# A change to a kernel

A Trainium2 kernel in Tile for eight cores. Each change is traced through the code before it is run; then its result is given, and at the end why.

## The reference

~~~python
import numpy as np
import jax
import jax.numpy as jnp
def _softmax(x, axis=-1):
    return jax.nn.softmax(x, axis=axis)
def _gelu(x):
    return jax.nn.gelu(x, approximate=True)
def _silu(x):
    return jax.nn.silu(x)
def _sigmoid(x):
    return jax.nn.sigmoid(x)
def _layernorm(x, axis=-1, eps=1e-5):
    m = jnp.mean(x, axis=axis, keepdims=True)
    v = jnp.var(x, axis=axis, keepdims=True)
    return (x - m) / jnp.sqrt(v + eps)
def _scatter_add(tgt, idx, src, axis=0):
    return tgt.at[idx].add(src)
def _segment_sum(src, seg, n):
    return jax.ops.segment_sum(src, seg, n)
kernel_name = 'mk_conv_seq_d2_conv_nchw128_168794'
def setup_float32(seed: int = 0):
    np.random.seed(seed)
    _w = jnp.asarray
    def _rec_inputs():
        import jax
        import jax.numpy as jnp
        _gk = jax.random.key(0)
        x = -0.0005207 + 1.001 * jax.random.normal(jax.random.fold_in(_gk, 1), (4, 128, 64, 64), jnp.float32)
        return x
    x = _rec_inputs()
    def _L0_conv_setup():
        import jax, jax.numpy as jnp
        import numpy as np
        key = jax.random.key(0)
        ks = jax.random.split(key, 9)
        B, C, IC, H, W = (4, 128, 64, 64, 64)
        s = 0.05
        return {'x': jax.random.normal(ks[0], (B, C, H, W), dtype=jnp.float32), 'g_w': jax.random.normal(ks[1], (IC, C), dtype=jnp.float32) * s, 'g_b': jax.random.normal(ks[2], (IC,), dtype=jnp.float32) * s, 'theta_w': jax.random.normal(ks[3], (IC, C), dtype=jnp.float32) * s, 'theta_b': jax.random.normal(ks[4], (IC,), dtype=jnp.float32) * s, 'phi_w': jax.random.normal(ks[5], (IC, C), dtype=jnp.float32) * s, 'phi_b': jax.random.normal(ks[6], (IC,), dtype=jnp.float32) * s, 'W_w': jax.random.normal(ks[7], (C, IC), dtype=jnp.float32) * s, 'W_b': jax.random.normal(ks[8], (C,), dtype=jnp.float32) * s}
    _L0_conv_all = _L0_conv_setup()
    _L0_conv_in = {k: v for k, v in _L0_conv_all.items() if k in ('g_w', 'g_b', 'theta_w', 'theta_b', 'phi_w', 'phi_b', 'W_w', 'W_b', )}
    del _L0_conv_all
    def _L1_conv_setup():
        import jax, jax.numpy as jnp
        import numpy as np
        B, C, H, W = (8, 128, 64, 64)
        key = jax.random.key(0)
        ks = jax.random.split(key, 7)
        s = 1.0 / np.sqrt(C)
        return {'x': jax.random.normal(ks[0], (B, C, H, W), dtype=jnp.float32), 'Wq': jax.random.normal(ks[1], (C, C), dtype=jnp.float32) * s, 'bq': jax.random.normal(ks[2], (C,), dtype=jnp.float32) * 0.01, 'Wk': jax.random.normal(ks[3], (C, C), dtype=jnp.float32) * s, 'bk': jax.random.normal(ks[4], (C,), dtype=jnp.float32) * 0.01, 'Wv': jax.random.normal(ks[5], (C, C), dtype=jnp.float32) * s, 'bv': jax.random.normal(ks[6], (C,), dtype=jnp.float32) * 0.01}
    _L1_conv_all = _L1_conv_setup()
    _L1_conv_in = {k: v for k, v in _L1_conv_all.items() if k in ('Wq', 'bq', 'Wk', 'bk', 'Wv', 'bv', )}
    del _L1_conv_all
    return {
        "x": x,
        "L0_conv_g_w": _L0_conv_in["g_w"],
        "L0_conv_g_b": _L0_conv_in["g_b"],
        "L0_conv_theta_w": _L0_conv_in["theta_w"],
        "L0_conv_theta_b": _L0_conv_in["theta_b"],
        "L0_conv_phi_w": _L0_conv_in["phi_w"],
        "L0_conv_phi_b": _L0_conv_in["phi_b"],
        "L0_conv_W_w": _L0_conv_in["W_w"],
        "L0_conv_W_b": _L0_conv_in["W_b"],
        "L1_conv_Wq": _L1_conv_in["Wq"],
        "L1_conv_bq": _L1_conv_in["bq"],
        "L1_conv_Wk": _L1_conv_in["Wk"],
        "L1_conv_bk": _L1_conv_in["bk"],
        "L1_conv_Wv": _L1_conv_in["Wv"],
        "L1_conv_bv": _L1_conv_in["bv"],
    }
def reference_float32(x, L0_conv_g_w, L0_conv_g_b, L0_conv_theta_w, L0_conv_theta_b, L0_conv_phi_w, L0_conv_phi_b, L0_conv_W_w, L0_conv_W_b, L1_conv_Wq, L1_conv_bq, L1_conv_Wk, L1_conv_bk, L1_conv_Wv, L1_conv_bv):
    import jax
    import jax.numpy as jnp
    def _L0_conv_ref(x, g_w, g_b, theta_w, theta_b, phi_w, phi_b, W_w, W_b):
        import jax, jax.numpy as jnp
        import numpy as np
        B, C, H, Wd = x.shape
        N = H * Wd
        xf = x.reshape(B, C, N)
        g_x = jnp.einsum('ic,bcn->bni', g_w, xf) + g_b
        theta_x = jnp.einsum('ic,bcn->bni', theta_w, xf) + theta_b
        phi_x = jnp.einsum('ic,bcn->bin', phi_w, xf) + phi_b[None, :, None]
        f = jnp.einsum('bni,bim->bnm', theta_x, phi_x)
        f_div_C = jax.nn.softmax(f, axis=-1)
        y = jnp.einsum('bnm,bmi->bni', f_div_C, g_x)
        y = y.transpose(0, 2, 1)
        W_y = jnp.einsum('ci,bin->bcn', W_w, y) + W_b[None, :, None]
        return (W_y + xf).reshape(B, C, H, Wd)
    def _L1_conv_ref(x, Wq, bq, Wk, bk, Wv, bv):
        import jax, jax.numpy as jnp
        import numpy as np
        B, C, H, W = (8, 128, 64, 64)
        b, c, h, w = x.shape
        n = h * w
        scale = 1.0 / jnp.sqrt(jnp.asarray(c, x.dtype))
        xf = x.reshape(b, c, n)
        q = jnp.einsum('oc,bcn->bno', Wq, xf) + bq
        k = jnp.einsum('oc,bcn->bcn', Wk, xf) + bk[None, :, None]
        v = jnp.einsum('oc,bcn->bno', Wv, xf) + bv
        attn = jax.nn.softmax(jnp.einsum('bnc,bcm->bnm', q, k) * scale, axis=-1)
        out = jnp.einsum('bnm,bmc->bnc', attn, v)
        return x + out.transpose(0, 2, 1).reshape(b, c, h, w)
    def _gn(v, G=32, eps=1e-5):
        B_, C_, H_, W_ = v.shape
        g = v.reshape(B_, G, C_ // G, H_, W_)
        m = jnp.mean(g, axis=(2, 3, 4), keepdims=True)
        s = jnp.var(g, axis=(2, 3, 4), keepdims=True)
        return ((g - m) / jnp.sqrt(s + eps)).reshape(v.shape)
    def _ln_c(v, eps=1e-6):
        m = jnp.mean(v, axis=1, keepdims=True)
        s = jnp.var(v, axis=1, keepdims=True)
        return (v - m) / jnp.sqrt(s + eps)
    def _ln_t(v, eps=1e-5):
        m = jnp.mean(v, axis=-1, keepdims=True)
        s = jnp.var(v, axis=-1, keepdims=True)
        return (v - m) / jnp.sqrt(s + eps)
    def _to_tokens(v):
        B_, C_, H_, W_ = v.shape
        return v.reshape(B_, C_, H_ * W_).transpose(0, 2, 1)
    def _from_tokens(t, like):
        B_, C_, H_, W_ = like.shape
        return t.transpose(0, 2, 1).reshape(B_, C_, H_, W_)
    x = _L0_conv_ref(x, L0_conv_g_w, L0_conv_g_b, L0_conv_theta_w, L0_conv_theta_b, L0_conv_phi_w, L0_conv_phi_b, L0_conv_W_w, L0_conv_W_b)
    x = _L1_conv_ref(x, L1_conv_Wq, L1_conv_bq, L1_conv_Wk, L1_conv_bk, L1_conv_Wv, L1_conv_bv)
    return x
_drawn_inputs = setup_float32
def setup_float32(seed=0):
    import zlib
    import numpy as np
    out = dict(_drawn_inputs(seed))
    spreads = {}
    factors = {'L0_conv_theta_b': 5.541,
     'L0_conv_phi_b': 64.0,
     'L1_conv_bq': 64.0,
     'L1_conv_bk': 64.0,
     'L1_conv_bv': 5.367}
    for name, (base, spread) in spreads.items():
        noise = np.random.default_rng([zlib.crc32(name.encode()), seed]).standard_normal(out[name].shape)
        drawn = base * np.exp(spread * noise) if base else spread * noise
        out[name] = jnp.asarray(drawn.astype(out[name].dtype))
    for name, factor in factors.items():
        out[name] = (out[name] * factor).astype(out[name].dtype)
    return out
def setup_inputs():
    return {k: jnp.asarray(v).astype(jnp.bfloat16) for k, v in setup_float32(0).items()}
def reference(**inputs):
    out = reference_float32(**{k: v.astype(jnp.float32) for k, v in inputs.items()})
    return jax.tree.map(lambda v: v.astype(jnp.bfloat16), out)
~~~

## The kernel

This version passes the check below.

~~~python
import concourse.bass as bass
import concourse.tile as tile
from concourse import mybir
from concourse.libnrt import (
    TRN2_NUM_CORES_PER_NODE,
    PhysicalAddress,
    get_dma_mask_from_physical,
    logical_to_physical_core_id,
)
import numpy as np
import ml_dtypes
BF = mybir.dt.bfloat16
F32 = mybir.dt.float32
ALU = mybir.AluOpType
ACTF = mybir.ActivationFunctionType
ET = mybir.EngineType
NODE = TRN2_NUM_CORES_PER_NODE
def input_shard_spec():
    return {}
def _same_map():
    a = [logical_to_physical_core_id(l, 0, trn_type="TRN2") for l in range(NODE)]
    b = [logical_to_physical_core_id(l, 1, trn_type="TRN2") for l in range(NODE)]
    return a == b
def _peer(arm, rank):
    lg = arm.logical - arm.logical % 8 + rank
    ph = logical_to_physical_core_id(lg, arm.node_id_4 & 1, trn_type="TRN2")
    pa = PhysicalAddress.from_phys(ph)
    return pa.rid, pa.pnc, get_dma_mask_from_physical(arm.pa.phys, ph)
def kernel(tc: tile.TileContext, ins: dict, outs: list) -> None:
    nc = tc.nc
    from contextlib import ExitStack
    with ExitStack() as st:
        _body(tc, nc, ins, outs[0], st)
def _body(tc, nc, ins, out, st):
    cst = st.enter_context(tc.sbuf_pool(name="cst", bufs=1))
    ppool = st.enter_context(tc.sbuf_pool(name="pp", bufs=6))
    wk = st.enter_context(tc.sbuf_pool(name="wk", bufs=2))
    ps_pool = st.enter_context(tc.psum_pool(name="ps", bufs=3))
    acc_pool = st.enter_context(tc.psum_pool(name="acc", bufs=1))
    def T(shape, dt, name):
        return cst.tile(shape, dt, name=name)
    idt = nc.inline_tensor(np.eye(128, dtype=ml_dtypes.bfloat16), name="idt")
    ident = T([128, 128], BF, "ident")
    wnat = T([128, 3, 128], BF, "wnat")
    wn0 = T([64, 3, 128], BF, "wn0")
    wwn = T([128, 128], BF, "wwn")
    warm = T([128, 512], BF, "warm")
    nc.vector.memset(warm[:], 1.0)
    nc.scalar.dma_start(out=ident[:], in_=idt[:, :])
    nc.sync.dma_start(out=wn0[:, 0, :], in_=ins["L0_conv_theta_w"][:, :])
    nc.scalar.dma_start(out=wn0[:, 1, :], in_=ins["L0_conv_phi_w"][:, :])
    pid = nc.sync.partition_id()
    xv = ins["x"].rearrange("b c (h y) w -> c b h (y w)", h=2)
    b_, h_ = pid // 2, pid % 2
    o_ = 1 - h_
    xo0 = T([128, 512], BF, "xo0")
    xoR = T([128, 3, 512], BF, "xoR")
    xtA = T([128, 4, 512], BF, "xtA")
    def ldx(dst, hh, a, n):
        nc.sync.dma_start(out=dst.rearrange("p (a b t) -> p a b t", a=1, b=1),
                          in_=xv[:, bass.ds(b_, 1), bass.ds(hh, 1), a:a + n])
    ldx(xo0[:], h_, 0, 512)
    ldx(xoR[:].rearrange("p a t -> p (a t)"), h_, 512, 1536)
    ldx(xtA[:].rearrange("p a t -> p (a t)"), o_, 0, 2048)
    xo = [xo0[:]] + [xoR[:, j, :] for j in range(3)]
    xs = xo + [xtA[:, j, :] for j in range(4)]
    thb = T([128, 1], BF, "thb")
    gb = T([128, 2], BF, "gb")
    wb = T([128, 1], BF, "wb")
    bq = T([128, 1], BF, "bq")
    bv = T([128, 1], BF, "bv")
    def col(name):
        return ins[name].rearrange("(p o) -> p o", o=1)
    nc.gpsimd.dma_start(out=thb[0:64, :], in_=col("L0_conv_theta_b"))
    nc.gpsimd.dma_start(out=thb[64:128, :], in_=col("L0_conv_theta_b"))
    nc.scalar.dma_start(out=wn0[:, 2, :], in_=ins["L0_conv_g_w"][:, :])
    g = [T([128, 4, 66], BF, f"g{j}") for j in range(8)]
    v = [T([128, 4, 130], BF, f"v{j}") for j in range(8)]
    for j in range(8):
        nc.gpsimd.memset(g[j][:, :, 64:66], 1.0)
    nc.gpsimd.memset(gb[:], 0.0)
    for j in range(8):
        nc.gpsimd.memset(v[j][:, :, 128:130], 1.0)
    nc.sync.dma_start(out=wwn[:, 0:64], in_=ins["L0_conv_W_w"][:, :])
    nc.sync.dma_start(out=wwn[:, 64:128], in_=ins["L0_conv_W_w"][:, :])
    nc.sync.dma_start(out=wnat[:, 0, :], in_=ins["L1_conv_Wq"][:, :])
    nc.sync.dma_start(out=wnat[:, 1, :], in_=ins["L1_conv_Wv"][:, :])
    nc.sync.dma_start(out=wnat[:, 2, :], in_=ins["L1_conv_Wk"][:, :])
    nc.sync.dma_start(out=gb[0:64, 0:1], in_=col("L0_conv_g_b"))
    nc.sync.dma_start(out=wb[:], in_=col("L0_conv_W_b"))
    nc.sync.dma_start(out=bq[:], in_=col("L1_conv_bq"))
    nc.sync.dma_start(out=bv[:], in_=col("L1_conv_bv"))
    ones = T([128, 2], BF, "ones")
    nc.vector.memset(ones[:], 1.0)
    NB = 8
    x1o = [T([128, 512], BF, f"x1o{j}") for j in range(4)]
    x1t = [T([128, 512], BF, f"x1t{j}") for j in range(4)]
    rbuf = [T([128, 8, 256], BF, f"rbuf{j}") for j in range(NB)]
    for j in range(NB):
        nc.gpsimd.memset(rbuf[j][:].rearrange("p a t -> p (a t)").bitcast(F32), 0.0)
    coll = st.enter_context(
        tc.collective(
            replica_groups=[list(range(8))],
            shared_outs=[t[:] for t in x1t + rbuf],
            sems=4 + NB,
        )
    )
    arms = NODE if _same_map() else 4 * NODE
    def bits(m):
        return bin(m).count("1")
    def send_x1(j):
        for arm in tc.SwitchCoreId([ET.Pool], n=arms):
            r = arm.logical % 8
            rid, pnc, mask = _peer(arm, r ^ 1)
            coll.remote_dma_fused([
                bass.RemoteDMATransfer(
                    dma_engine_mask=mask, srcs=[x1o[j][:]],
                    dsts=[bass.Dst(x1t[j][:], rid=rid, pnc=pnc, write_sem=coll.sems[j].sem)],
                )
            ])
            coll.wait_inc(coll.sems[j], bits(mask), acquire=[x1t[j][:]])
    def send_out(j):
        for arm in tc.SwitchCoreId([ET.Pool], n=arms):
            r = arm.logical % 8
            if r:
                rid, pnc, mask = _peer(arm, 0)
                coll.remote_dma_fused([
                    bass.RemoteDMATransfer(
                        dma_engine_mask=mask, srcs=[rbuf[j][:, 0, :]],
                        dsts=[bass.Dst(rbuf[j][:, r, :], rid=rid, pnc=pnc, write_sem=coll.sems[4 + j].sem)],
                    )
                ])
            else:
                me = arm.pa.phys
                lg0 = arm.logical
                tot = 0
                for o in range(1, 8):
                    po = logical_to_physical_core_id(lg0 + o, arm.node_id_4 & 1, trn_type="TRN2")
                    tot += bits(get_dma_mask_from_physical(po, me))
                coll.wait_inc(coll.sems[4 + j], tot, acquire=[rbuf[j][:]])
    def PS(name):
        return ps_pool.tile([128, 1024], F32, name="ps", tag="ps")
    def AB(k):
        return acc_pool.tile([128, 512], F32, name=f"acc{k}", tag=f"acc{k}")
    wT = T([128, 3, 128], BF, "wT")
    wT1 = T([128, 2, 128], BF, "wT1")
    wwT = T([128, 2, 128], BF, "wwT")
    wbt = T([128, 1], F32, "wbt")
    ksc = T([128, 1], F32, "ksc")
    bqf = T([128, 1], F32, "bqf")
    def warmup(n):
        p = AB(0)
        for k in range(n):
            nc.tensor.matmul(p[:], warm[:, 0:128], warm[:], start=True, stop=True)
    def prep0():
        warmup(9)
        pw = [ps_pool.tile([128, 16, 128], BF, name="pw", tag="ps") for _ in range(2)]
        for k in range(2):
            for d in range(2):
                nc.tensor.transpose(pw[k][:, 0, d * 64:d * 64 + 64], wn0[:, k, :], ident[0:64, 0:64])
        nc.vector.tensor_copy(wT[:, 0, :], pw[0][:, 0, :])
        nc.scalar.copy(wT[:, 1, :], pw[1][:, 0, :])
        warmup(2)
    def prep_g():
        pg = ps_pool.tile([128, 16, 128], BF, name="pg", tag="ps")
        nc.tensor.transpose(pg[:, 0, 0:64], wn0[:, 2, :], ident[0:64, 0:64])
        nc.vector.tensor_copy(wT[:, 2, 0:64], pg[:, 0, 0:64])
    def prep1():
        pw2 = ps_pool.tile([128, 16, 128], BF, name="pw2", tag="ps")
        for k in range(2):
            nc.tensor.transpose(pw2[:, k, :], wnat[:, k, :], ident[:])
        nc.tensor.transpose(pw2[:, 2, :], wwn[:], ident[:])
        nc.vector.memset(wwT[:], 0.0)
        nc.vector.tensor_copy(wT1[:], pw2[:, 0:2, :])
        nc.vector.tensor_copy(wwT[0:64, 0, :], pw2[0:64, 2, :])
        nc.vector.tensor_copy(wwT[64:128, 1, :], pw2[64:128, 2, :])
    def prep2():
        pw3 = PS("pw3")
        nc.tensor.matmul(pw3[:, 0:2], wwT[:, 0, :], gb[:], start=True, stop=False, skip_group_check=True)
        nc.tensor.matmul(pw3[:, 4:6], wnat[:, 2, :], ones[:], start=False, stop=True, skip_group_check=True)
        nc.vector.tensor_scalar(wbt[:], pw3[:, 0:1], wb[:], None, op0=ALU.add)
        nc.vector.tensor_scalar(ksc[:], pw3[:, 4:5], float(128.0 ** -0.5), None, op0=ALU.mult)
        nc.vector.tensor_copy(bqf[:], bq[:])
    th = [T([128, 512], BF, f"th{j}") for j in range(4)]
    ph = [T([128, 512], BF, f"ph{j}") for j in range(8)]
    q1 = [T([128, 512], BF, f"q1{j}") for j in range(4)]
    x1s = x1o + x1t
    def first():
        p = PS("p")
        nc.tensor.matmul(p[:, 0:512], wT[:, 0, :], xo[0], start=True, stop=True)
        nc.vector.tensor_scalar(th[0][:], p[:, 0:512], thb[:], None, op0=ALU.add)
        p = PS("p")
        nc.tensor.matmul(p[:, 0:512], wT[:, 1, :], xo[0], start=True, stop=True)
        nc.scalar.copy(ph[0][:], p[:, 0:512])
    def proj_theta(j):
        p = PS("p")
        nc.tensor.matmul(p[:, 0:512], wT[:, 0, :], xo[j], start=True, stop=True)
        nc.vector.tensor_scalar(th[j][:], p[:, 0:512], thb[:], None, op0=ALU.add)
    def proj_kv(j, phi=True):
        p = PS("p")
        if phi:
            nc.tensor.matmul(p[:, 0:512], wT[:, 1, :], xs[j], start=True, stop=True)
        for k in range(4):
            nc.tensor.matmul(p[:, 512 + 64 * k:576 + 64 * k], xs[j][:, k * 128:(k + 1) * 128],
                             wT[:, 2, 0:64], start=(k == 0), stop=(k == 3), skip_group_check=True)
        if phi:
            nc.vector.tensor_copy(ph[j][:], p[:, 0:512])
        nc.vector.tensor_copy(g[j][:, :, 0:64], p[:, 512:768].rearrange("p (k i) -> p k i", k=4))
    G = []
    seg_first, seg_last, seg_kind, bank = set(), set(), {}, {}
    l0n = [0] * 4
    def A(n, qb):
        for _ in range(n):
            G.append(("0", qb, l0n[qb]))
            l0n[qb] += 1
    nseg = {}
    seg_no = [0]
    def B(qq, *chs, start=True, end=True):
        for k, ch in enumerate(chs):
            i = len(G)
            G.append(("1", qq, ch))
            if k == 0 and start:
                seg_first.add(i)
                seg_no[0] += 1
            bank[i] = seg_no[0] % 2 if qq >= 6 or 3 in chs else 1
            if k == len(chs) - 1 and end:
                seg_last.add(i)
                seg_kind[i] = nseg.get(qq, 0)
                nseg[qq] = nseg.get(qq, 0) + 1
    for _ in range(4):
        A(2, 0); A(2, 1)
    A(8, 0); A(8, 1)
    A(2, 2); B(0, 0, 4); A(2, 2); B(1, 0, 4); A(2, 2); B(2, 0, 4, end=False); A(2, 2); B(2, 1, 5, start=False)
    A(2, 2); B(3, 0, 4, end=False); A(2, 2); B(3, 1, 5, start=False); A(4, 2)
    A(2, 3); B(0, 1, 5); A(2, 3); B(1, 1, 5); A(4, 3)
    B(4, 0, 4, end=False); A(2, 3); B(4, 1, 5, 2, 6, start=False); A(2, 3); B(0, 2, 6); A(2, 3)
    B(5, 0, 4, 1, 5, end=False); A(2, 3); B(5, 2, 6, start=False)
    B(1, 2, 6); B(2, 2, 6); B(3, 2, 6); B(6, 0, 4, 1, 5, 2, 6, 3, 7)
    for qq in range(6):
        B(qq, 3, 7)
    B(7, 0, 4, 1, 5, 2, 6, 3, 7)
    NG = len(G)
    assert NG == 128 and l0n == [16] * 4
    cover = {}
    for k in G:
        assert k not in cover
        cover[k] = 1
    e0 = [G.index(("0", qb, 15)) for qb in range(4)]
    pst, pt, acc = {}, {}, {}
    part = {}
    done = set()
    def S(i):
        L, qb, c = G[i]
        p = PS("p")
        pst[i] = p
        if L == "0":
            ch, half = divmod(c, 2)
            for t in range(2):
                k = half * 2 + t
                lo = 64 * t
                nc.tensor.matmul(p[:, t * 512:(t + 1) * 512], ph[ch][lo:lo + 64, k * 128:(k + 1) * 128],
                                 th[qb][lo:lo + 64, :], start=True, stop=True)
        else:
            assert ("q", qb // 2) in done, (i, G[i])
            qs = q1[qb // 2][:, (qb % 2) * 256:(qb % 2) * 256 + 256]
            for k in range(4):
                nc.tensor.matmul(p[:, k * 256:(k + 1) * 256], x1s[c][:, k * 128:(k + 1) * 128], qs,
                                 start=(k % 2 == 0), stop=(k % 2 == 1), skip_group_check=True)
    def EXP(i):
        pt[i] = ppool.tile([128, 1024], BF, name="pt", tag="pt")
        nc.scalar.activation(pt[i][:], pst.pop(i)[:], ACTF.Exp)
    def PV(i):
        L, qb, c = G[i]
        p = pt.pop(i)
        if L == "0":
            if c == 0:
                acc["0", qb] = AB(1 if qb == 1 else 0)
            a = acc["0", qb]
            ch, half = divmod(c, 2)
            for t in range(2):
                k = half * 2 + t
                for s in range(4):
                    nc.tensor.matmul(a[:, s * 128:s * 128 + 65], p[:, t * 512 + s * 128:t * 512 + (s + 1) * 128],
                                     g[ch][:, k, 0:65], start=(c == 0 and t == 0 and s == 0),
                                     stop=(c == 15 and t == 1), skip_group_check=True)
        else:
            assert ("v", c) in done, (i, G[i])
            f, l = i in seg_first, i in seg_last
            if f:
                acc["1", qb] = AB(bank[i])
            a = acc["1", qb]
            for k in range(4):
                for s in range(2):
                    nc.tensor.matmul(a[:, s * 256:s * 256 + 129], p[:, k * 256 + s * 128:k * 256 + (s + 1) * 128],
                                     v[c][:, k, 0:129], start=(f and k == 0 and s == 0),
                                     stop=(l and k == 3), skip_group_check=True)
            if l:
                seg_end(qb, seg_kind[i], nseg[qb])
    rstat = T([128, 32], F32, "rstat")
    ysb, yT = {}, {}
    def l0_norm(qb):
        a = acc["0", qb][:].rearrange("p (s e) -> p s e", s=4)
        rc = rstat[:, 4 * qb:4 * qb + 4].unsqueeze(2)
        nc.vector.reciprocal(rc, a[:, :, 64:65])
        y = wk.tile([128, 4, 64], BF, name="y", tag="y")
        nc.vector.tensor_tensor(y[:], a[:, :, 0:64], rc.to_broadcast([128, 4, 64]), op=ALU.mult)
        ysb[qb] = y
    def l0_tr(qb):
        p = ps_pool.tile([128, 16, 128], BF, name="ptr", tag="ps")
        y = ysb.pop(qb)
        for s in range(2):
            nc.tensor.transpose(p[:, s, :], y[:, 2 * s:2 * s + 2, :].rearrange("p a i -> p (a i)"), ident[:])
        t = wk.tile([128, 2, 128], BF, name="yT", tag="yT")
        nc.vector.tensor_copy(t[:], p[:, 0:2, :])
        yT[qb] = t
    def l0_w(qb):
        p = PS("p")
        t = yT.pop(qb)
        for s in range(4):
            nc.tensor.matmul(p[:, s * 128:(s + 1) * 128], wwT[:, s % 2, :], t[:, s // 2, :],
                             start=(s == 0), stop=(s == 3), skip_group_check=True)
        nc.vector.scalar_tensor_tensor(x1o[qb][:], p[:, 0:512], wbt[:], xo[qb], op0=ALU.add, op1=ALU.add)
        send_x1(qb)
    def l1_q(qb):
        p = PS("p")
        nc.tensor.matmul(p[:, 0:512], wT1[:, 0, :], x1o[qb][:], start=True, stop=True)
        nc.vector.tensor_scalar(q1[qb][:], p[:, 0:512], bqf[:], ksc[:], op0=ALU.add, op1=ALU.mult)
        done.add(("q", qb))
    def l1_v(ch):
        p = PS("p")
        for k in range(4):
            nc.tensor.matmul(p[:, 128 * k:128 * k + 128], x1s[ch][:, k * 128:(k + 1) * 128],
                             wT1[:, 1, :], start=(k == 0), stop=(k == 3), skip_group_check=True)
        nc.vector.tensor_copy(v[ch][:, :, 0:128], p[:, 0:512].rearrange("p (k i) -> p k i", k=4))
        done.add(("v", ch))
    osb = {}
    order = []
    def seg_end(qq, k, n):
        a = acc["1", qq][:].rearrange("p (s e) -> p s e", s=2)[:, :, 0:129]
        if k < n - 1:
            if k == 0:
                part[qq] = T([128, 2, 129], F32, f"part{qq}")
                nc.vector.tensor_copy(part[qq][:], a)
            else:
                nc.vector.tensor_tensor(part[qq][:], a, part[qq][:], op=ALU.add)
            return
        o = wk.tile([128, 2, 128], BF, name="o", tag="o")
        if k:
            t = part[qq][:]
            nc.vector.tensor_tensor(t, a, t, op=ALU.add)
            a = t
        rc = rstat[:, 16 + 2 * qq:18 + 2 * qq].unsqueeze(2)
        nc.vector.reciprocal(rc, a[:, :, 128:129])
        nc.vector.tensor_tensor(o[:], a[:, :, 0:128], rc.to_broadcast([128, 2, 128]), op=ALU.mult)
        osb[qq] = o
        order.append(qq)
    ov = out.rearrange("b c (h q y) w -> q c b h (y w)", h=2, q=NB)
    def l1_out(qq, last=False):
        p = ps_pool.tile([128, 16, 128], BF, name="ptr", tag="ps")
        o = osb.pop(qq)
        for s in range(2):
            nc.tensor.transpose(p[:, s, :], o[:, s, :], ident[:])
        nc.vector.scalar_tensor_tensor(rbuf[qq][:, 0, :], p[:, 0:2, :].rearrange("p s q -> p (s q)"), bv[:],
                                       x1o[qq // 2][:, (qq % 2) * 256:(qq % 2) * 256 + 256],
                                       op0=ALU.add, op1=ALU.add)
        send_out(qq)
        rv = rbuf[qq][:].rearrange("p (b h) t -> p h b t", b=4)
        for h in range(2):
            eng = nc.scalar if last and h else nc.sync
            eng.dma_start(out=ov[qq][:, :, h, :], in_=rv[:, h])
    tasks = {}
    def at(step, fn, *a):
        tasks.setdefault(step, []).append((fn, a))
    for c, step in ((1, -1), (2, 3), (3, 7), (4, 9), (5, 11), (6, 13), (7, 15)):
        at(step, proj_kv, c)
    at(17, prep1)
    at(19, prep2)
    at(21, proj_theta, 2)
    at(23, proj_theta, 3)
    for qb in range(4):
        e = e0[qb] + 1
        at(e, l0_norm, qb)
        at(e + 1, l0_tr, qb)
        at(e + 3, l0_w, qb)
        at(e + 5, l1_q, qb)
        at(e + 7, l1_v, qb)
        at(e + 9, l1_v, 4 + qb)
    LA = 2
    with tc.manual_schedule(engines={ET.PE, ET.Activation, ET.DVE}):
        prep0()
        first()
        ns = 0
        pend, pend2 = [], []
        for i in range(-LA, NG):
            while ns < NG and (ns <= i + LA or (ns <= i + LA + 1 and ns and G[ns][0] == "0" and G[ns][2] % 2)):
                S(ns)
                EXP(ns)
                ns += 1
            if i == -LA:
                prep_g()
                proj_theta(1)
            if i == -LA + 1:
                proj_kv(0, False)
            for fn, a in tasks.pop(i, []):
                fn(*a)
            if i >= 0:
                PV(i)
                for qq in pend2:
                    l1_out(qq)
                pend2, pend = pend, list(order)
                order.clear()
        for qq in pend2:
            l1_out(qq)
        for s in sorted(tasks):
            for fn, a in tasks[s]:
                fn(*a)
        for qq in pend:
            l1_out(qq, True)
~~~

## The check

Each version is built for the chip and then run in the instruction-level simulator with its race detector on. The run must end, and the outputs must be finite and agree with the reference within bounds. A version can fail by a data race, a semaphore race, a deadlock, NaN or inf, wrong values, a read of memory that it has not written, or a refusal by the build. The simulator fills memory that was never written with NaN and refuses most reads of bytes that still belong to an earlier tile. Tile gives a tile its slot at its first write; tiles of one tag take their slots in the order in which the code first writes them, while other ready work may be reordered; a deadlock over slots is found when the kernel is built.

## Change 1, to the kernel above

~~~diff
--- before.py
+++ after.py
@@ -46,9 +46,9 @@
     wwn = T([128, 128], BF, "wwn")
     warm = T([128, 512], BF, "warm")
     nc.vector.memset(warm[:], 1.0)
+    nc.gpsimd.dma_start(out=wn0[:, 0, :], in_=ins["L0_conv_theta_w"][:, :])
+    nc.gpsimd.dma_start(out=wn0[:, 1, :], in_=ins["L0_conv_phi_w"][:, :])
     nc.scalar.dma_start(out=ident[:], in_=idt[:, :])
-    nc.sync.dma_start(out=wn0[:, 0, :], in_=ins["L0_conv_theta_w"][:, :])
-    nc.scalar.dma_start(out=wn0[:, 1, :], in_=ins["L0_conv_phi_w"][:, :])
     pid = nc.sync.partition_id()
     xv = ins["x"].rearrange("b c (h y) w -> c b h (y w)", h=2)
     b_, h_ = pid // 2, pid % 2
@@ -95,13 +95,16 @@
     NB = 8
     x1o = [T([128, 512], BF, f"x1o{j}") for j in range(4)]
     x1t = [T([128, 512], BF, f"x1t{j}") for j in range(4)]
-    rbuf = [T([128, 8, 256], BF, f"rbuf{j}") for j in range(NB)]
+    W8 = [256] * (NB - 1) + [260]
+    rbuf = [T([128, 8, W8[j]], BF, f"rbuf{j}") for j in range(NB)]
+    stat = rbuf[NB - 1][:, :, 256:260]
     for j in range(NB):
         nc.gpsimd.memset(rbuf[j][:].rearrange("p a t -> p (a t)").bitcast(F32), 0.0)
+    nc.gpsimd.memset(stat, 1.0)
     coll = st.enter_context(
         tc.collective(
             replica_groups=[list(range(8))],
-            shared_outs=[t[:] for t in x1t + rbuf],
+            shared_outs=[t[:] for t in x1t + rbuf + v[4:]],
             sems=4 + NB,
         )
     )
@@ -116,9 +119,15 @@
                 bass.RemoteDMATransfer(
                     dma_engine_mask=mask, srcs=[x1o[j][:]],
                     dsts=[bass.Dst(x1t[j][:], rid=rid, pnc=pnc, write_sem=coll.sems[j].sem)],
-                )
+                ),
             ])
-            coll.wait_inc(coll.sems[j], bits(mask), acquire=[x1t[j][:]])
+            coll.remote_dma_fused([
+                bass.RemoteDMATransfer(
+                    dma_engine_mask=mask, srcs=[v[j][:]],
+                    dsts=[bass.Dst(v[4 + j][:], rid=rid, pnc=pnc, write_sem=coll.sems[j].sem)],
+                ),
+            ])
+            coll.wait_inc(coll.sems[j], 2 * bits(mask), acquire=[x1t[j][:], v[4 + j][:]])
     def send_out(j):
         for arm in tc.SwitchCoreId([ET.Pool], n=arms):
             r = arm.logical % 8
@@ -148,12 +157,15 @@
     wbt = T([128, 1], F32, "wbt")
     ksc = T([128, 1], F32, "ksc")
     bqf = T([128, 1], F32, "bqf")
+    thf = T([128, 1], F32, "thf")
+    bvf = T([128, 1], F32, "bvf")
     def warmup(n):
         p = AB(0)
         for k in range(n):
             nc.tensor.matmul(p[:], warm[:, 0:128], warm[:], start=True, stop=True)
     def prep0():
-        warmup(9)
+        warmup(6)
+        nc.vector.tensor_copy(thf[:], thb[:])
         pw = [ps_pool.tile([128, 16, 128], BF, name="pw", tag="ps") for _ in range(2)]
         for k in range(2):
             for d in range(2):
@@ -181,17 +193,23 @@
         nc.vector.tensor_scalar(wbt[:], pw3[:, 0:1], wb[:], None, op0=ALU.add)
         nc.vector.tensor_scalar(ksc[:], pw3[:, 4:5], float(128.0 ** -0.5), None, op0=ALU.mult)
         nc.vector.tensor_copy(bqf[:], bq[:])
+        nc.vector.tensor_copy(bvf[:], bv[:])
     th = [T([128, 512], BF, f"th{j}") for j in range(4)]
     ph = [T([128, 512], BF, f"ph{j}") for j in range(8)]
     q1 = [T([128, 512], BF, f"q1{j}") for j in range(4)]
     x1s = x1o + x1t
     def first():
-        p = PS("p")
-        nc.tensor.matmul(p[:, 0:512], wT[:, 0, :], xo[0], start=True, stop=True)
-        nc.vector.tensor_scalar(th[0][:], p[:, 0:512], thb[:], None, op0=ALU.add)
-        p = PS("p")
-        nc.tensor.matmul(p[:, 0:512], wT[:, 1, :], xo[0], start=True, stop=True)
-        nc.scalar.copy(ph[0][:], p[:, 0:512])
+        for h in range(2):
+            p = PS("p")
+            c = slice(h * 256, h * 256 + 256)
+            nc.tensor.matmul(p[:, 0:256], wT[:, 0, :], xo[0][:, c], start=True, stop=True)
+            nc.tensor.matmul(p[:, 512:768], wT[:, 1, :], xo[0][:, c], start=True, stop=True)
+            if h == 0:
+                nc.vector.tensor_scalar(th[0][:, c], p[:, 0:256], thb[:], None, op0=ALU.add)
+                nc.vector.tensor_copy(ph[0][:, c], p[:, 512:768])
+            else:
+                nc.scalar.activation(th[0][:, c], p[:, 0:256], ACTF.Identity, bias=thf[:])
+                nc.scalar.copy(ph[0][:, c], p[:, 512:768])
     def proj_theta(j):
         p = PS("p")
         nc.tensor.matmul(p[:, 0:512], wT[:, 0, :], xo[j], start=True, stop=True)
@@ -215,6 +233,7 @@
             l0n[qb] += 1
     nseg = {}
     seg_no = [0]
+    fin = [False]
     def B(qq, *chs, start=True, end=True):
         for k, ch in enumerate(chs):
             i = len(G)
@@ -222,7 +241,7 @@
             if k == 0 and start:
                 seg_first.add(i)
                 seg_no[0] += 1
-            bank[i] = seg_no[0] % 2 if qq >= 6 or 3 in chs else 1
+            bank[i] = seg_no[0] % 2 if fin[0] else 1
             if k == len(chs) - 1 and end:
                 seg_last.add(i)
                 seg_kind[i] = nseg.get(qq, 0)
@@ -235,6 +254,8 @@
     A(2, 3); B(0, 1, 5); A(2, 3); B(1, 1, 5); A(4, 3)
     B(4, 0, 4, end=False); A(2, 3); B(4, 1, 5, 2, 6, start=False); A(2, 3); B(0, 2, 6); A(2, 3)
     B(5, 0, 4, 1, 5, end=False); A(2, 3); B(5, 2, 6, start=False)
+    fin[0] = True
+    seg_no[0] = 1
     B(1, 2, 6); B(2, 2, 6); B(3, 2, 6); B(6, 0, 4, 1, 5, 2, 6, 3, 7)
     for qq in range(6):
         B(qq, 3, 7)
@@ -320,7 +341,6 @@
             nc.tensor.matmul(p[:, s * 128:(s + 1) * 128], wwT[:, s % 2, :], t[:, s // 2, :],
                              start=(s == 0), stop=(s == 3), skip_group_check=True)
         nc.vector.scalar_tensor_tensor(x1o[qb][:], p[:, 0:512], wbt[:], xo[qb], op0=ALU.add, op1=ALU.add)
-        send_x1(qb)
     def l1_q(qb):
         p = PS("p")
         nc.tensor.matmul(p[:, 0:512], wT1[:, 0, :], x1o[qb][:], start=True, stop=True)
@@ -332,7 +352,9 @@
             nc.tensor.matmul(p[:, 128 * k:128 * k + 128], x1s[ch][:, k * 128:(k + 1) * 128],
                              wT1[:, 1, :], start=(k == 0), stop=(k == 3), skip_group_check=True)
         nc.vector.tensor_copy(v[ch][:, :, 0:128], p[:, 0:512].rearrange("p (k i) -> p k i", k=4))
+        send_x1(ch)
         done.add(("v", ch))
+        done.add(("v", ch + 4))
     osb = {}
     order = []
     def seg_end(qq, k, n):
@@ -345,6 +367,14 @@
                 nc.vector.tensor_tensor(part[qq][:], a, part[qq][:], op=ALU.add)
             return
         o = wk.tile([128, 2, 128], BF, name="o", tag="o")
+        if qq == 7:
+            rc = wk.tile([128, 2], F32, name="rc", tag="rc")
+            nc.vector.reciprocal(rc[:].unsqueeze(2), a[:, :, 128:129])
+            nc.vector.tensor_scalar(o[:, 0, :], a[:, 0, 0:128], rc[:, 0:1], None, op0=ALU.mult)
+            nc.scalar.activation(o[:, 1, :], a[:, 1, 0:128], ACTF.Identity, scale=rc[:, 1:2])
+            nc.vector.tensor_copy(stat[:, 0, 1:3].unsqueeze(2), a[:, :, 128:129])
+            osb[qq] = o
+            return
         if k:
             t = part[qq][:]
             nc.vector.tensor_tensor(t, a, t, op=ALU.add)
@@ -355,19 +385,38 @@
         osb[qq] = o
         order.append(qq)
     ov = out.rearrange("b c (h q y) w -> q c b h (y w)", h=2, q=NB)
-    def l1_out(qq, last=False):
-        p = ps_pool.tile([128, 16, 128], BF, name="ptr", tag="ps")
-        o = osb.pop(qq)
+    def early_stat():
+        c1 = wk.tile([128, 30], F32, name="c1", tag="c1")
+        nc.vector.tensor_scalar(c1[:], rstat[:, 0:30], 1e-25, None, op0=ALU.is_ge)
+        c2 = wk.tile([128, 30], F32, name="c2", tag="c2")
+        nc.vector.scalar_tensor_tensor(c2[:], rstat[:, 0:30], 1e25, c1[:], op0=ALU.is_le, op1=ALU.mult)
+        nc.vector.tensor_reduce(stat[:, 0, 0:1], c2[:], mybir.AxisListType.X, op=ALU.min)
+    lastp = []
+    def pre_last():
         for s in range(2):
-            nc.tensor.transpose(p[:, s, :], o[:, s, :], ident[:])
-        nc.vector.scalar_tensor_tensor(rbuf[qq][:, 0, :], p[:, 0:2, :].rearrange("p s q -> p (s q)"), bv[:],
-                                       x1o[qq // 2][:, (qq % 2) * 256:(qq % 2) * 256 + 256],
-                                       op0=ALU.add, op1=ALU.add)
+            p = PS("p")
+            nc.tensor.matmul(p[:, 0:128], ident[:], x1o[3][:, 256 + s * 128:384 + s * 128], start=True, stop=False)
+            lastp.append(p)
+    def l1_out(qq):
+        if qq == 7:
+            o = osb.pop(qq)
+            for s in range(2):
+                nc.tensor.matmul(lastp[s][:, 0:128], o[:, s, :], ident[:], start=False, stop=True)
+            nc.scalar.activation(rbuf[qq][:, 0, 0:128], lastp[0][:, 0:128], ACTF.Identity, bias=bvf[:])
+            nc.vector.tensor_scalar(rbuf[qq][:, 0, 128:256], lastp[1][:, 0:128], bvf[:], None, op0=ALU.add)
+        else:
+            p = ps_pool.tile([128, 16, 128], BF, name="ptr", tag="ps")
+            o = osb.pop(qq)
+            for s in range(2):
+                nc.tensor.transpose(p[:, s, :], o[:, s, :], ident[:])
+            nc.vector.scalar_tensor_tensor(rbuf[qq][:, 0, :], p[:, 0:2, :].rearrange("p s q -> p (s q)"), bv[:],
+                                           x1o[qq // 2][:, (qq % 2) * 256:(qq % 2) * 256 + 256],
+                                           op0=ALU.add, op1=ALU.add)
         send_out(qq)
         rv = rbuf[qq][:].rearrange("p (b h) t -> p h b t", b=4)
         for h in range(2):
-            eng = nc.scalar if last and h else nc.sync
-            eng.dma_start(out=ov[qq][:, :, h, :], in_=rv[:, h])
+            eng = nc.scalar if qq == 7 and h else nc.sync
+            eng.dma_start(out=ov[qq][:, :, h, :], in_=rv[:, h, :, 0:256])
     tasks = {}
     def at(step, fn, *a):
         tasks.setdefault(step, []).append((fn, a))
@@ -381,10 +430,9 @@
         e = e0[qb] + 1
         at(e, l0_norm, qb)
         at(e + 1, l0_tr, qb)
-        at(e + 3, l0_w, qb)
+        at(e + 2, l0_w, qb)
+        at(e + 4, l1_v, qb)
         at(e + 5, l1_q, qb)
-        at(e + 7, l1_v, qb)
-        at(e + 9, l1_v, 4 + qb)
     LA = 2
     with tc.manual_schedule(engines={ET.PE, ET.Activation, ET.DVE}):
         prep0()
@@ -403,16 +451,17 @@
                 proj_kv(0, False)
             for fn, a in tasks.pop(i, []):
                 fn(*a)
+            if i == NG - 1:
+                for qq in pend2 + pend:
+                    l1_out(qq)
+                pend2, pend = [], []
+                early_stat()
+                pre_last()
             if i >= 0:
                 PV(i)
                 for qq in pend2:
                     l1_out(qq)
                 pend2, pend = pend, list(order)
                 order.clear()
-        for qq in pend2:
-            l1_out(qq)
-        for s in sorted(tasks):
-            for fn, a in tasks[s]:
-                fn(*a)
-        for qq in pend:
-            l1_out(qq, True)
+        l1_out(7)
+        assert not tasks and not order
~~~

### Trace

1. Hunks in order.
   - `wn0[:, 0/1, :]` loads move to the gpsimd queue.
   - `rbuf[7]` widens to [128, 8, 260]; `stat` is its columns 256:260. `v[4:]` joins `shared_outs`.
   - `send_x1` sends `x1o[j]` and `v[j]` on `coll.sems[j]`, waiting for `2 * bits(mask)`.
   - New `thf`, `bvf`; warmup goes 9 to 6; `first` is split into column halves over DVE and ACT.
   - Bank choice now depends on `fin`, with `seg_no` reset to 1.
   - `send_x1` moves from `l0_w` to `l1_v`; `l1_v(4 + qb)` is gone.
   - `seg_end` and `l1_out` get a qq 7 path; `early_stat` and `pre_last` are new; task steps and the tail change.

2. Moved loads. `wn0[:, 0/1, :]` are still written before `prep0` transposes them, and Tile derives the semaphore from the tile access. The queue change carries no ordering assumption. Closed.

3. Widened `rbuf[7]`. Per partition it holds 8*260 = 2080 bf16, or 1040 F32 words, so the bitcast memset divides evenly. `memset(stat, 1.0)` follows it, so every byte is written. `send_out(7)` sends slot 0 (520 bytes) to slot r, the same shape at both ends. The store reads `rv[:, h, :, 0:256]`, shape [128, 4, 256], matching `ov[qq][:, :, h, :]`. Stat columns never reach the output. Growth is 64 bytes per partition.

4. Semaphore in `send_x1`. Can the wait pass with only one transfer landed? Each transfer adds `bits(mask)`. The wait is for twice that, and only this pair's two transfers touch `sems[j]`, so the target is reached only when both have landed. The Trainium skill's DMA page warns that two DMAs sharing a semaphore fool a wait for a partial count; here the wait is for the whole total, so no intermediate value is consumed. Each core issues both sends before waiting, so the pair cannot block each other.

5. Who writes `v[4+j]`? Locally, only the gpsimd memset of 128:130, before `tc.collective(... v[4:])`, just as `rbuf` is cleared before it. Later local writes: `l1_v` runs for 0..3 only. The remote write covers all 130 columns, ones included, since the sender's `v[j]` had its 128:130 memset. The wait acquires both `x1t[j][:]` and `v[4 + j][:]`, so `PV` reads of `v[c]`, traced later, depend on it. Sources `x1o[j]` and `v[j]` are not rewritten after the send. The values are right: the peer's v for its own half is what `l1_v(4+j)` used to compute from `x1t[j]`.

6. Schedule indices. L0 blocks 0 and 1 fill 0..31, with e0 = 23 and 31. From 32: B(0,0,4) at 34, 35; B(2,0,4) at 42, 43; B(2,1,5) at 46, 47; e0[2] = 59. B(4,0,4) is at 72; e0[3] = 91; B(5,2,6) at 92, 93; B(1,2,6) at 94; B(6) at 100..107; B(0..5,3,7) at 108..119; B(7) at 120..127.
   - qb 0: w at 26, v at 28, q at 29. S(34) is issued at step 32; PV(35) needs v4, marked at 28.
   - qb 1: v 36, q 37. S(42) is at 40; PV(46) needs v1.
   - qb 2: v 64, q 65. S(72) is at 70; PV(78) needs v2.
   - qb 3: v 96, q 97. S(100) is at 98; PV(106) needs v3.
   
   Every assert holds, and `x1o` is written by `l0_w` two steps before `l1_v`. The last task is at 97, so `tasks` empties.

7. Accumulator banks. Before `fin` all layer-1 segments use acc1. L0 block 1 leaves it with `l0_norm(1)` at step 32, before PV(34). After the reset: B(1) is number 2, bank 0; B(2) 1; B(3) 0; B(6) 1; B(0) 0, alternating; B(5) is number 11, bank 1; B(7) number 12, bank 0. Is acc0 still L0 block 3's at PV(94)? `l0_norm(3)` runs at step 92, so its last reader precedes. The open segment B(5) in acc1 ends at 93, before B(2) starts at 96. No two open accumulators share a bank.

8. `first`. Each `p` is two banks: theta output in 0:256, phi in 512:768, one bank each, both `start=True`. DVE takes half 0 and ACT half 1, on separate PSUM tiles and disjoint columns of `th[0]` and `ph[0]`. All 512 columns are written. `thf` is copied from `thb` in `prep0`, before the ACT bias reads it. The ps tag sees pw, pw, p, p over three slots, each evacuated by an instruction earlier in the manual order.

9. qq 7 in `seg_end`. B(7) is a single segment, so k = 0 and n = 1, and skipping the partial sum is right. DVE and ACT both read acc0; could they collide in a bank? Tile orders same-bank accesses of two engines within a tensor. ACT's pointer scale is legal by the ScalarE page. `stat[:, 0, 1:3].unsqueeze(2)` is [128, 2, 1], as is `a[:, :, 128:129]`.

10. `early_stat` reads `rstat[:, 0:30]`: L0 writes 0..15, and qq 0..6 write 16..29. qq 5 ends at 119, before step 127. Columns 30, 31 are neither written nor read. The reduction is a min of 0/1 values into bf16, not a sum, so nothing is rounded. The argument order of `tensor_reduce` in the builder is not shown, a small remaining doubt.

11. `pre_last` at step 127: S(127) and its EXP were issued at step 125, so ps slots come free and two are held to the end; PV(127) takes none. `ident.T @ x1o[3][:, 256+s*128:...]` opens each group in its own bank; later `o[:, s, :].T @ ident` adds with `start=False`. Between them PV(127) writes only acc0, a different bank, so the has_written bits survive. The result is x1 plus the transposed o, and `bvf` (from `prep2`) is added by ACT on tile 0 and DVE on tile 1. Both halves of slot 0 are written before `send_out(7)`.

12. Tail. qq 5 ends at 119 and goes out at 121, so `pend` lists are empty at 127. qq 7 does not enter `order`, so `l1_out(7)` runs once and the final assert holds. Tag `o` has at most two live tiles: the next is written at i+2, and the one after only at i+4, after the first went out at i+2.

13. Weighing. No fault was found. The riskiest new access is the remote write into `v[4+j]` with a shared semaphore; it is closed by `wait_inc(coll.sems[j], 2 * bits(mask), acquire=[x1t[j][:], v[4 + j][:]])` and by listing `v[4:]` in `shared_outs` after the memsets. What remains is builder acceptance of the new calls. The forecast is a pass.

Verdict before the run: it passes the check (chance of passing: 77 in 100).

### Result

The version passed the check.

## Why change 1 passed

A near version produced NaN or inf:

~~~text
concourse.bass_interp.WorkerFailure: Worker process crashed during simulation: 3 (exit code 1), 4 (exit code 1), 8 (exit code 1)
Worker 3 raised bass_rust.NonfiniteError: rbuf7_193 has 3 nan elements, 0.0089456106870229%
(The other workers' errors are in this exception's `raised`, and on stderr.)
~~~

From that version to this one:

~~~diff
--- before.py
+++ after.py
@@ -96,7 +96,7 @@
     x1o = [T([128, 512], BF, f"x1o{j}") for j in range(4)]
     x1t = [T([128, 512], BF, f"x1t{j}") for j in range(4)]
-    W8 = [256] * (NB - 1) + [262]
+    W8 = [256] * (NB - 1) + [260]
     rbuf = [T([128, 8, W8[j]], BF, f"rbuf{j}") for j in range(NB)]
-    stat = rbuf[NB - 1][:].rearrange("p a t -> p (a t)").bitcast(F32).rearrange("p (a t) -> p a t", a=8)[:, :, 128:131]
+    stat = rbuf[NB - 1][:, :, 256:260]
     for j in range(NB):
         nc.gpsimd.memset(rbuf[j][:].rearrange("p a t -> p (a t)").bitcast(F32), 0.0)
~~~

The easiest place to break was the statistics tail inside `rbuf[7]`, a bf16 tile that `send_out(7)` ships as bf16. `stat = rbuf[NB - 1][:, :, 256:260]` keeps the tail bf16, so `tensor_copy(stat[:, 0, 1:3]...)` casts each softmax row sum to a bf16 number that is finite when the sum is. The other two columns hold the 0/1 flag and the memset 1.0.

The near version laid an F32 view (`128:131`) over bf16 columns 256:262. Each fp32 sum then filled two bf16 elements, and its low half is arbitrary mantissa bits; where bits 7 to 14 of that half are all ones and its mantissa is non-zero, it reads as a bf16 NaN. The message fits: 3 / (128 * 262) = 3 / 33536 = 0.0089456 %, so one 262-wide slot was checked, likely the send's source `rbuf[j][:, 0, :]`. The columns are not named, but the low halves of the sums are all that is left: only the tail differs between the versions, the high half of a finite fp32 value is a finite bf16 value, and the low halves of 0.0 and 1.0 are zero.

The deciding rule comes from the message together with the code: a tile's values are checked for NaN in the type in which they are accessed, whatever the writer meant. The output reads only `0:256` in the version that passed, so the tail does not enter the result there.

On a chip. No chip run of this version is shown, and a pass in the simulator leaves that open.

The trace in hindsight. The forecast was right, but the real risk was only partly seen. Step 3 closed the tail by shapes, `memset(stat, 1.0)` and the `0:256` store; step 9 quoted the write of the sums without asking in which type they land. Step 10 considered bf16 only for the 0/1 flag.

Recounted, the 2080 elements, 1040 words and 64 bytes of growth, the schedule indices of step 6, and the banks of step 7 all hold. Step 4's conclusion also holds because `wait_inc` by default only declares the count and holds no engine.

The result settles step 10's doubt about the `tensor_reduce` arguments, and the builder's acceptance left open in step 13.

To carry over. When a change packs fp32 data into a bf16 tile through a bitcast view, check in which type a later send reads those bytes, because the low half of a finite fp32 value can be a bf16 NaN to the checker.
